# A change to a kernel

A Trainium2 kernel in Tile. Each change is traced through the code before it is run; then its result is given, and at the end why.

## The inputs

From the reference program:

~~~python
kernel_name = 'mk_adj_preln_d1_adj_256_c98efe'
def setup_inputs(seed: int = 0):
    np.random.seed(seed)
    _w = jnp.asarray
    def _rec_inputs():
        import jax
        import jax.numpy as jnp
        _gk = jax.random.key(seed)
        x = 7.22e-05 + 1 * jax.random.normal(jax.random.fold_in(_gk, 1), (32, 512, 256), jnp.float32)
        _w = (1.0 + jnp.arange(512, dtype=jnp.float32)) ** -0.5
        _w = _w / _w.mean()
        _pij = jnp.clip(0.0625 * _w[:, None] * _w[None, :], 0.0, 1.0)
        _a = jax.random.uniform(jax.random.fold_in(_gk, 2), (32, 512, 512)) < _pij
        _a = jnp.logical_or(_a, jnp.swapaxes(_a, -1, -2))
        _a = jnp.logical_or(_a, jnp.eye(512, dtype=bool))
        _af = _a.astype(jnp.float32)
        adj = _af
        return x, adj
    x, adj = _rec_inputs()
    def _L0_gnn_setup():
        import jax, jax.numpy as jnp
        import numpy as np
        from jax import lax
        DIM = 256
        EPS = 1e-05
        def _bn(h, g, b, m, v):
            scale = g / jnp.sqrt(v + EPS)
            return h * scale[None, :, None] + (b - m * scale)[None, :, None]
        def _conv1d(h, w, pad):
            return lax.conv_general_dilated(h, w, window_strides=(1,), padding=[(pad, pad)], dimension_numbers=('NCH', 'OIH', 'NCH'))
        key = jax.random.key(seed)
        ks = jax.random.split(key, 16)
        bs, n, d = (16, 2048, DIM)
        s = 0.05
        return {'x': jax.random.normal(ks[0], (bs, n, d), jnp.float32), 'mask': jnp.ones((bs, n, n), jnp.float32), 'w_se': jax.random.normal(ks[1], (3, d), jnp.float32) * s, 'b_se': jnp.zeros((3,), jnp.float32), 'conv1_w': jax.random.normal(ks[2], (d, d, 1), jnp.float32) * s, 'bn1_g': jnp.ones((d,), jnp.float32), 'bn1_b': jnp.zeros((d,), jnp.float32), 'bn1_m': jnp.zeros((d,), jnp.float32), 'bn1_v': jnp.ones((d,), jnp.float32), 'conv2_w': jax.random.normal(ks[3], (d, d, 17), jnp.float32) * s, 'bn2_g': jnp.ones((d,), jnp.float32), 'bn2_b': jnp.zeros((d,), jnp.float32), 'bn2_m': jnp.zeros((d,), jnp.float32), 'bn2_v': jnp.ones((d,), jnp.float32), 'w_msg': jax.random.normal(ks[4], (d, d), jnp.float32) * s, 'b_msg': jnp.zeros((d,), jnp.float32), 'w_ih': jax.random.normal(ks[5], (3 * d, 2 * d), jnp.float32) * s, 'b_ih': jnp.zeros((3 * d,), jnp.float32), 'w_hh': jax.random.normal(ks[6], (3 * d, d), jnp.float32) * s, 'b_hh': jnp.zeros((3 * d,), jnp.float32)}
    _L0_gnn_all = _L0_gnn_setup()
    _L0_gnn_in = {k: v for k, v in _L0_gnn_all.items() if k in ('w_se', 'b_se', 'conv1_w', 'bn1_g', 'bn1_b', 'bn1_m', 'bn1_v', 'conv2_w', 'bn2_g', 'bn2_b', 'bn2_m', 'bn2_v', 'w_msg', 'b_msg', 'w_ih', 'b_ih', 'w_hh', 'b_hh', )}
    del _L0_gnn_all
    return {
        "x": x,
        "adj": adj,
        "L0_gnn_w_se": _L0_gnn_in["w_se"],
        "L0_gnn_b_se": _L0_gnn_in["b_se"],
        "L0_gnn_conv1_w": _L0_gnn_in["conv1_w"],
        "L0_gnn_bn1_g": _L0_gnn_in["bn1_g"],
        "L0_gnn_bn1_b": _L0_gnn_in["bn1_b"],
        "L0_gnn_bn1_m": _L0_gnn_in["bn1_m"],
        "L0_gnn_bn1_v": _L0_gnn_in["bn1_v"],
        "L0_gnn_conv2_w": _L0_gnn_in["conv2_w"],
        "L0_gnn_bn2_g": _L0_gnn_in["bn2_g"],
        "L0_gnn_bn2_b": _L0_gnn_in["bn2_b"],
        "L0_gnn_bn2_m": _L0_gnn_in["bn2_m"],
        "L0_gnn_bn2_v": _L0_gnn_in["bn2_v"],
        "L0_gnn_w_msg": _L0_gnn_in["w_msg"],
        "L0_gnn_b_msg": _L0_gnn_in["b_msg"],
        "L0_gnn_w_ih": _L0_gnn_in["w_ih"],
        "L0_gnn_b_ih": _L0_gnn_in["b_ih"],
        "L0_gnn_w_hh": _L0_gnn_in["w_hh"],
        "L0_gnn_b_hh": _L0_gnn_in["b_hh"],
    }
~~~

## The kernel

This version passes the check below.

~~~python
from contextlib import ExitStack
import concourse.bass as bass
import concourse.tile as tile
from concourse import mybir
from concourse.masks import make_identity
from concourse._compat import with_exitstack
F32 = mybir.dt.float32
AF = mybir.ActivationFunctionType
ALU = mybir.AluOpType
PSUM = bass.MemoryType.PSUM
P = 128
EPS = 1e-5
TAPS = 17
PAD = 8
_VECS = [
    ("bn1_g", 2), ("bn1_b", 2), ("bn1_m", 2), ("bn1_v", 2),
    ("bn2_g", 2), ("bn2_b", 2), ("bn2_m", 2), ("bn2_v", 2),
    ("b_ih", 6), ("b_hh", 6),
]
_COL = {}
_NCOL = 0
for _n, _w in _VECS:
    _COL[_n] = _NCOL
    _NCOL += _w
from itertools import islice
G = 4
U = 29
V = U + 1
Q = 18
TURNED = 8
LEAD = 9
ORDER = (3, 0, 4, 2, 1)
GSCALE = (0.5, -0.5, -1.0 / 6.0, 1.0 / 6.0, 1.0)
@with_exitstack
def kernel_body(
    ctx: ExitStack,
    tc: tile.TileContext,
    x: bass.AP,
    adj: bass.AP,
    vecs: bass.AP,
    b_se: bass.AP,
    b_msg: bass.AP,
    w_se: bass.AP,
    w_msg: bass.AP,
    conv1_w: bass.AP,
    conv2_w: bass.AP,
    w_ih: bass.AP,
    w_hh: bass.AP,
    out: bass.AP,
):
    nc = tc.nc
    B, N, D = x.shape
    NT = N // P
    ND = D // P
    NG = B // G
    NR = ND * G
    NU = G * U
    NH = ND * NU
    NZ = 2 * NH
    RV = NR * V
    const = ctx.enter_context(tc.tile_pool(name="const", bufs=1))
    front = ctx.enter_context(tc.tile_pool(name="front", bufs=2))
    cv = ctx.enter_context(tc.tile_pool(name="cv", bufs=1))
    dram = ctx.enter_context(tc.tile_pool(name="dram", bufs=1, space=bass.MemoryType.DRAM))
    cps = ctx.enter_context(tc.tile_pool(name="cps", bufs=2, space=PSUM))
    bps = ctx.enter_context(tc.tile_pool(name="bps", bufs=1, space=PSUM))
    acc = ctx.enter_context(tc.tile_pool(name="acc", bufs=2, space=PSUM))
    gps = ctx.enter_context(tc.tile_pool(name="gps", bufs=3, space=PSUM))
    ctx.enter_context(tc.manual_schedule())
    late = None
    now = 10.0
    def elements(t):
        n = 1
        for k in t.shape[1:]:
            n *= k
        return n
    class Engine:
        def __init__(self, engine, fixed, each):
            self.engine, self.fixed, self.each, self.free = engine, fixed, each, 0.0
        def behind(self, other):
            self.free = max(self.free, other.free + 0.1)
        def __getattr__(self, name):
            def issue(*tiles, **more):
                size = max(elements(t) for t in tiles if hasattr(t, "shape"))
                self.free = max(self.free, now) + self.fixed + self.each * size
                getattr(self.engine, name)(*tiles, **more)
            return issue
    dve, act = Engine(nc.vector, 0.12, 0.00108), Engine(nc.scalar, 0.16, 0.0009)
    def matmul(ps, lhsT, rhs, **more):
        nonlocal now
        now += max(0.22, elements(ps) / 600.0)
        nc.tensor.matmul(ps, lhsT, rhs, **more)
    def turn(ps, a):
        nonlocal now
        now += 0.11
        nc.tensor.transpose(ps, a, ident)
    def matmul_sum(ps, pairs):
        for i, (lhsT, rhs) in enumerate(pairs):
            matmul(ps, lhsT, rhs, start=(i == 0), stop=(i == len(pairs) - 1))
    def bank():
        return gps.tile([P, N], F32, name="ps_g")
    LATER = []
    def later(t, f):
        LATER.append((t, f))
    def settle():
        while LATER:
            LATER.pop(0)[1]()
    XS, HT, HB, HR, HG, XN, XR = {}, {}, {}, {}, {}, {}, {}
    NORMS, NORM_AT = {}, {}
    HD = {b: dram.tile([P, ND, N], F32, name=f"hd{b}") for b in range(B)}
    ND_ = {(b, d): dram.tile([P, N], F32, name=f"nd{b}_{d}") for b in range(B) for d in range(ND)}
    begun = 0
    def fetch(b, xs=None):
        XS[b] = front.tile([P, NT, D], F32, name="x_sb", bufs=2) if xs is None else xs
        nc.sync.dma_start(XS[b], x[b].rearrange("(c p) d -> p c d", p=P))
    def load(b, xs=None):
        if b not in XS:
            fetch(b, xs)
        NORMS[b] = norm(b)
        NORM_AT[b] = now + 7.0 if b >= G else 0.0
    def load_row(b):
        HR[b] = front.tile([P, ND, N], F32, name="hT", bufs=2)
        nc.sync.dma_start(HR[b], HD[b])
    def load_graph(b):
        if b < B and b not in HG and begun > b:
            HG[b] = front.tile([P, ND, N], F32, name="hTg", bufs=1)
            nc.sync.dma_start(HG[b], HD[b])
    def load_gates(b):
        if b >= B or b in HB:
            return
        HB[b] = late.tile([P, ND, N], F32, name="hTb", bufs=2)
        nc.sync.dma_start(HB[b], HD[b])
    def load_sums(b, d):
        if b < B and (b, d) not in XN:
            XN[b, d] = late.tile([P, N], F32, name="xnb", bufs=2)
            nc.sync.dma_start(XN[b, d], ND_[b, d])
    fetch(0)
    vec = const.tile([P, _NCOL], F32)
    nc.sync.dma_start(vec, vecs)
    w1 = const.tile([P, ND, D], F32)
    nc.sync.dma_start(w1, conv1_w)
    prep_ctx = ExitStack()
    prep = prep_ctx.enter_context(tc.tile_pool(name="prep", bufs=1))
    wraw = prep.tile([P, ND, 2, 3, 3, D], F32)
    nc.gpsimd.memset(wraw[:, :, 0, 0, 0, :], 0.0)
    wflat = wraw.rearrange("p i a b c o -> p i (a b c) o")
    wmsg = const.tile([P, ND, D + 3], F32)
    nc.sync.dma_start(wmsg[:, :, :D], w_msg)
    nc.sync.dma_start(wmsg[:, :, D:], w_se)
    bmsg = const.tile([P, D + 3], F32)
    nc.sync.dma_start(bmsg[:, :D], b_msg.to_broadcast([P, D]))
    nc.sync.dma_start(bmsg[:, D:], b_se.rearrange("k o -> o k").to_broadcast([P, 3]))
    ident = const.tile([P, P], F32)
    make_identity(nc, ident)
    mhalf = const.tile([P, 4], F32)
    nc.gpsimd.memset(mhalf, -0.5)
    def rsqrt(dst, var):
        n = dst.shape[-1]
        t = front.tile([P, 4], F32, name="veps")
        dve.tensor_scalar(t[:, :n], var, EPS, None, op0=ALU.add)
        nc.gpsimd.tensor_tensor(dst, t[:, :n], mhalf[:, :n], op=ALU.pow)
    def bn_affine(name):
        g, bb, m, v = (vec[:, _COL[f"{name}_{k}"] : _COL[f"{name}_{k}"] + ND] for k in "gbmv")
        sc = const.tile([P, ND], F32, name=f"{name}_scale")
        sh = const.tile([P, ND], F32, name=f"{name}_shift")
        rs = front.tile([P, ND], F32, name="bn_rs")
        rsqrt(rs, v)
        dve.tensor_tensor(sc, g, rs, op=ALU.mult)
        t = front.tile([P, ND], F32, name="bn_t")
        dve.tensor_tensor(t, m, sc, op=ALU.mult)
        dve.tensor_tensor(sh, bb, t, op=ALU.subtract)
        return sc, sh
    h1 = const.tile([P, Q, NR, V], F32)
    for q, v in ((slice(0, LEAD), slice(0, 1)), (slice(Q - 1, Q), slice(V - 2, V - 1)), (slice(0, Q), slice(V - 1, V))):
        nc.gpsimd.memset(h1[:, q, :, v], 0.0)
    class Graphs:
        def __init__(self):
            self.masks, self.asked = {}, 0
            self.aug = front.tile([P, NT, 5], F32, name="aug", bufs=1)
            self.augr = front.tile([P, NT, 4, 32], F32, name="augr", bufs=1)
            self.augl = front.tile([P, NT, 32], F32, name="augl", bufs=1)
            nc.gpsimd.memset(self.aug, 1.0)
            nc.gpsimd.memset(self.augr, 0.0)
            nc.gpsimd.memset(self.augl, -1.0)
            self.left = front.tile([P, P], F32, name="left", bufs=1)
            self.right = front.tile([P, N], F32, name="right", bufs=1)
        def ask(self, more):
            for k in range(self.asked, min(self.asked + more, NT * B)):
                b, c = k // NT, k % NT
                m = self.masks[b, c] = front.tile([P, N], F32, name="m_sb", bufs=3)
                rows = adj[b].rearrange("(k i) m -> i k m", i=32)
                if b < TURNED:
                    nc.sync.dma_start(m, adj[b, c * P : (c + 1) * P, :])
                for g in range(P // 32 if b >= TURNED else 0):
                    at = c * P + 32 * g
                    nc.sync.dma_start(
                        m[32 * g : 32 * g + 32, :].rearrange("i (k j) -> i k j", j=32),
                        rows[:, :, at : at + 32],
                    )
                self.asked = k + 1
    gr = Graphs()
    def norm(b):
        xs = XS[b]
        st = front.tile([P, NT, 6], F32, name="st")
        mv = front.tile([P, NT, 2], F32, name="mv")
        for c in range(NT):
            dve.bn_stats(st[:, c, :], xs[:, c, :])
            dve.bn_aggr(mv[:, c, :], st[:, c, :])
            if c % 2:
                yield 0.0
        rstd = front.tile([P, NT], F32, name="rstd")
        rsqrt(rstd, mv[:, :, 1])
        yield dve.free + 1.5
        shift = front.tile([P, NT], F32, name="shift")
        dve.scalar_tensor_tensor(
            shift, mv[:, :, 0], -1.0, rstd, op0=ALU.mult, op1=ALU.mult
        )
        yield dve.free + 0.2
        for c in range(NT):
            act.activation(
                xs[:, c, :], xs[:, c, :], AF.Identity, bias=shift[:, c : c + 1],
                scale=rstd[:, c : c + 1],
            )
            if c % 2:
                yield act.free + 0.2
    def norm_some(b):
        if now < NORM_AT[b]:
            return False
        NORM_AT[b] = next(NORMS[b], NORM_AT[b])
        if NORMS[b].gi_frame is None:
            del NORMS[b]
        return True
    def norm_t(b, d):
        xn = XS[b]
        if d == 0:
            HT[b] = front.tile([P, ND, N], F32, name="hT", bufs=2)
        ps = bank()
        for c in range(NT):
            turn(ps[:, c * P : (c + 1) * P], xn[:, c, d * P : (d + 1) * P])
        act.activation(HT[b][:, d, :], ps, AF.Relu)
        if d == ND - 1:
            XS.pop(b)
            nc.scalar.dma_start(HD[b], HT[b])
    def conv1(b, o):
        hT = HT[b] if b < G else HR[b]
        ps = bank()
        matmul_sum(ps, [(w1[:, i, o * P : (o + 1) * P], hT[:, i, :]) for i in range(ND)])
        r, h = o * G + b % G, V - 2
        blocks = ps[:, : Q * h].rearrange("p (v q) -> p q v", q=Q)
        for dst, src in (
            (h1[:, LEAD:, r, :h], blocks[:, :LEAD, :]),
            (h1[:, :LEAD, r, 1 : h + 1], blocks[:, LEAD:, :]),
            (h1[:, LEAD : LEAD + N - Q * h, r, h], ps[:, Q * h :]),
        ):
            act.activation(
                dst, src, AF.Relu, bias=bn1_sh[:, o : o + 1], scale=bn1_sc[:, o : o + 1],
            )
    def fives(src, n, new):
        flat = src.rearrange("p q e -> p (q e)")
        def get(k, some=n):
            return src[:, k : k + 3 * some - 2 : 3, :]
        def sub(dst, a, b):
            some = n if a < 3 else n - 1
            dve.tensor_tensor(dst[:, :some, :], get(a, some), get(b, some), op=ALU.subtract)
            if a > 2:
                at = [src[:, 3 * n - 3 + b, :], flat[:, (b - 3) * RV + 1 : (b - 2) * RV + 1]]
                dve.tensor_tensor(
                    dst[:, some, :], flat[:, (a - 3) * RV + 1 : (a - 2) * RV + 1], at[b > 2],
                    op=ALU.subtract,
                )
        def less2(dst, a, b):
            dve.scalar_tensor_tensor(dst, a, -2.0, b, op0=ALU.mult, op1=ALU.add)
        d1 = new()
        sub(d1, 3, 1)
        yield d1
        for a, b in ((2, 0), (4, 2)):
            t = new()
            sub(t, a, b)
            yield None
            if b == 0:
                less2(t, t, d1)
            else:
                less2(t, d1, t)
            yield t
        f2 = new()
        sub(f2, 3, 2)
        yield None
        t = new()
        sub(t, 2, 1)
        yield None
        less2(t, t, f2)
        yield t
        less2(f2, get(1), f2)
        yield f2
    def operands():
        for x1 in fives(
            h1.rearrange("p q r v -> p q (r v)"), 6,
            lambda: cv.tile([P, 6, RV], F32, name="x1", bufs=3),
        ):
            yield None
            if x1 is not None:
                yield from fives(x1, 2, lambda: cv.tile([P, 2, RV], F32, name="x2", bufs=6))
    def ends(x2):
        xd = cv.tile([P, 2, RV], F32, name="xd", bufs=2)
        d0 = x2[:, 0, :]
        d02 = bass.AP(d0.tensor, d0.offset, [d0.ap[0], (1, 2), (1, RV)])
        dve.tensor_tensor(
            xd, d02, x2[:, 1:2, :].to_broadcast([P, 2, RV]), op=ALU.subtract
        )
        return xd
    WD = [dram.tile([P, 3, ND, D], F32, name=f"wd{n}") for n in range(25)]
    def taps_of(get, new, inplace):
        t = new()
        dve.scalar_tensor_tensor(t, get(1), 2.0, get(0), op0=ALU.mult, op1=ALU.add)
        dve.scalar_tensor_tensor(t, get(2), 4.0, t, op0=ALU.mult, op1=ALU.add)
        yield t
        yield get(0)
        yield get(2)
        t = new()
        dve.tensor_tensor(t, get(0), get(1), op=ALU.subtract)
        dve.tensor_tensor(t, t, get(2), op=ALU.add)
        yield t
        s = t if inplace else new()
        dve.scalar_tensor_tensor(s, get(1), 2.0, t, op0=ALU.mult, op1=ALU.add)
        yield s
    WS, W_AT = [], []
    def new_w():
        return cv.tile([P, 3, ND, D], F32, name="w", bufs=3)
    def weights_first():
        outer = [
            taps_of(
                lambda k, i=i: wraw[:, i, :, :, k, :],
                lambda i=i: prep.tile([P, 2, 3, D], F32, name=f"g{i}", bufs=1),
                True,
            )
            for i in range(ND)
        ]
        for j1 in ORDER:
            g = []
            for o in outer:
                g.append(next(o))
                yield 0.0
            inner = [
                taps_of(
                    lambda k, i=i: g[i][:, :, k, :],
                    lambda i=i: prep.tile([P, 2, D], F32, name=f"gg{i}", bufs=2),
                    False,
                )
                for i in range(ND)
            ]
            for j2 in ORDER:
                gg = []
                for i in range(ND):
                    gg.append(next(inner[i]))
                    yield 0.0
                yield dve.free + 0.1
                w = new_w()
                for i in range(ND):
                    act.activation(
                        w[:, :2, i, :], gg[i], AF.Copy, scale=GSCALE[j1] * GSCALE[j2]
                    )
                nc.scalar.dma_start(WD[len(WS)][:, :2], w[:, :2])
                WS.append(w)
                W_AT.append(act.free + 0.2)
                yield 0.0
    def weights_again(m):
        w = new_w()
        k = 2 if m < 50 else 3
        nc.sync.dma_start(w[:, :k], WD[m % 25][:, :k])
        WS.append(w)
        W_AT.append(now + 6.0)
    def third_weight(m):
        w = WS[m]
        dve.tensor_tensor(w[:, 2], w[:, 0], w[:, 1], op=ALU.add)
        nc.gpsimd.dma_start(WD[m % 25][:, 2], w[:, 2])
    SUMS = []
    def sum_all():
        while SUMS:
            SUMS.pop(0)()
        settle()
    def summed(g):
        y = None
        def add(dst, a, b, op=ALU.add):
            SUMS.append(lambda: dve.tensor_tensor(dst, a, b, op=op))
        def copy(dst, src, scale):
            SUMS.append(lambda: later(
                dve.free + 0.1, lambda: act.activation(dst, src, AF.Copy, scale=scale)
            ))
        def more(dst, a, k, b, op=ALU.add):
            SUMS.append(
                lambda: dve.scalar_tensor_tensor(dst, a, k, b, op0=ALU.mult, op1=op)
            )
        def both(dst, got):
            ps, mid = got
            if mid is None:
                act.activation(dst, ps, AF.Copy)
                return
            dve.tensor_tensor(
                dst.rearrange("p (h n) -> p h n", h=2), ps.rearrange("p (h n) -> p h n", h=2),
                mid[:, None, :].to_broadcast([P, 2, NH]), op=ALU.add,
            )
        for j1 in ORDER:
            got = yield
            n3 = cv.tile([P, NZ], F32, name="n", bufs=3)
            both(n3, got)
            got = yield
            sum_all()
            z = cv.tile([P, 3, NZ], F32, name="z")
            zends = z[:, 0:3:2, :]
            both(z[:, 0, :], got)
            add(z[:, 0, :], z[:, 0, :], n3)
            got = yield
            both(z[:, 2, :], got)
            more(z[:, 2, :], n3, 4.0, z[:, 2, :])
            got = yield
            n2 = cv.tile([P, NZ], F32, name="n", bufs=3)
            both(n2, got)
            got = yield
            n1 = cv.tile([P, NZ], F32, name="n1")
            both(n1, got)
            add(n2, n1, n2, ALU.subtract)
            more(n1, n1, 2.0, n2, ALU.subtract)
            add(zends, zends, n1[:, None, :].to_broadcast([P, 2, NZ]))
            more(z[:, 1, :], n3, 2.0, n2)
            if j1 == 3:
                y = cv.tile([P, 3, 3, NZ], F32, name="y")
                copy(y[:, :, 0], z, 1.0)
                copy(y[:, :, 1], z, 2.0)
                copy(y[:, :, 2], z, 4.0)
            elif j1 in (0, 4):
                add(y[:, :, j1 // 2], y[:, :, j1 // 2], z)
            else:
                for f in range(3):
                    add(y[:, :, f], y[:, :, f], z, ALU.subtract if (f, j1) == (1, 2) else ALU.add)
        SUMS.append(lambda: EVAC.extend(
            (y, b, o) for b in range(g * G, (g + 1) * G) for o in range(ND)
        ))
        yield
    EVAC = []
    def evacuate():
        y, b, o = EVAC[0]
        if b >= G and b - G not in gated or act.free > now + 0.3:
            return False
        EVAC.pop(0)
        act.behind(dve)
        if o == 0:
            XC[b] = late.tile([P, ND, Q * U], F32, name="xconv", bufs=4)
        c = o * NU + b % G * U
        act.activation(
            XC[b][:, o, :].rearrange("p (u h k) -> p k h u", h=2, k=9),
            y.rearrange("p e f (h n) -> p (e f) h n", h=2)[:, :, :, c : c + U],
            AF.Identity, bias=bn2_sh[:, o : o + 1], scale=bn2_sc[:, o : o + 1],
        )
        if o == ND - 1:
            evacuated[b] = act.free + 0.2
        return True
    AHEAD = 3
    XC, evacuated, gated = {}, {}, set()
    X2, X_AT, XD = [], [], {}
    at_product = 0
    freed, made, made_at = -1, 0, 0.0
    def all_operands():
        for _ in range(NG):
            yield from operands()
    xs = all_operands()
    def operand_some():
        nonlocal freed
        if len(X2) >= min(at_product + 1 + AHEAD, 25 * NG) or len(X2) >= 25 * made:
            return False
        if len(X2) == 25 * (made - 1) and now < made_at:
            return False
        got = next(xs)
        if got is not None:
            X2.append(got)
            X_AT.append(dve.free + 0.2)
            if len(X2) % 25 == 21:
                freed = len(X2) // 25
        return True
    prepare, prepare_at = weights_first(), 16.0
    def prepare_some():
        nonlocal prepare_at
        if len(WS) >= 25 or len(WS) >= at_product + 3 or now < prepare_at:
            return False
        prepare_at = next(prepare)
        return True
    def convolution():
        nonlocal at_product
        def sides(t, first=0):
            return t.rearrange("p (r v) -> p r v", v=V)[:, :, first : first + U]
        def product(ps, *terms):
            for o in range(ND):
                matmul_sum(
                    ps[:, o * NU : (o + 1) * NU].rearrange("p (b u) -> p b u", u=U),
                    [
                        (w[:, k, i, o * P : (o + 1) * P], rows[:, i * G : (i + 1) * G, :])
                        for k, rows in terms
                        for i in range(ND)
                    ],
                )
        for g in range(NG):
            sums = summed(g)
            next(sums)
            done = None
            for n in range(25):
                at_product = m = 25 * g + n
                if n == 5:
                    yield lambda: not EVAC
                while 25 <= len(WS) < min(m + 3, 25 * NG):
                    weights_again(len(WS))
                if m == 24:
                    late_pools()
                yield lambda: len(X2) > m and len(WS) > m
                if 25 <= m + 1 < 50:
                    third_weight(m + 1)
                for k in (m, m + 1):
                    if 25 <= k < len(X2) and k not in XD:
                        XD[k] = ends(X2[k])
                        X_AT[k] = dve.free + 0.2
                yield max(X_AT[m], W_AT[m])
                w, x2 = WS[m], X2[m]
                ps = cps.tile([P, N], F32, name="ps_c")[:, :NZ]
                if g == 0:
                    d0, d1, d2 = sides(x2[:, 0, :]), sides(x2[:, 1, :]), sides(x2[:, 0, :], 1)
                    product(ps[:, :NH], (0, d0), (1, d1))
                    if done is not None:
                        sums.send(done)
                    yield now
                    product(ps[:, NH:], (0, d1), (1, d2))
                    mid = None
                else:
                    psb = bps.tile([P, N], F32, name="ps_b")[:, :NH]
                    product(psb, (2, sides(x2[:, 1, :])))
                    mid = cv.tile([P, NH], F32, name="mid", bufs=2)
                    act.activation(mid, psb, AF.Copy)
                    if done is not None:
                        sums.send(done)
                    yield now
                    for k in range(2):
                        product(ps[:, k * NH : (k + 1) * NH], (k, sides(XD[m][:, k, :])))
                    del XD[m]
                WS[m] = X2[m] = None
                done = ps, mid
                at_product = m + 1
                yield now
            sums.send(done)
    def late_pools():
        nonlocal late, wih, whh
        prep_ctx.close()
        late = ctx.enter_context(tc.tile_pool(name="late", bufs=1))
        whh = late.tile([P, ND, 3 * D], F32, name="whh")
        wih = late.tile([P, 2 * ND, 3 * D], F32, name="wih")
        nc.sync.dma_start(whh, w_hh)
        nc.sync.dma_start(wih, w_ih)
    wih = whh = None
    def messages(b, msg, c):
        ps = bank()[:, : D + 3]
        matmul_sum(ps, [(HG[b][:, i, c * P : (c + 1) * P], wmsg[:, i, :]) for i in range(ND)])
        dve.tensor_tensor(msg[:, c, :], ps[:, :D], bmsg[:, :D], op=ALU.add)
        dve.tensor_tensor(gr.aug[:, c, :3], ps[:, D:], bmsg[:, D:], op=ALU.add)
        if c % 2:
            m = msg[:, c - 1 : c + 1, :]
            later(dve.free + 0.1, lambda: act.activation(m, m, AF.Relu))
    def factors():
        aug, augl = gr.aug, gr.augl
        sq = front.tile([P, NT, 3], F32, name="sq")
        dve.tensor_tensor(sq, aug[:, :, :3], aug[:, :, :3], op=ALU.mult)
        dve.tensor_reduce(aug[:, :, 4:5], sq, axis=mybir.AxisListType.X, op=ALU.add)
        dve.tensor_scalar(augl[:, :, :3], aug[:, :, :3], 2.0, None, op0=ALU.mult)
        dve.tensor_scalar(augl[:, :, 3:4], aug[:, :, 4:5], -1.0, None, op0=ALU.mult)
        dve.tensor_copy(
            gr.augr[:, :, :, :5], aug[:, :, None, :].to_broadcast([P, NT, 4, 5])
        )
    def factors_t():
        ps = bank()
        turn(ps[:, :P], gr.augl.rearrange("p c k -> p (c k)"))
        act.activation(gr.left, ps[:, :P], AF.Copy)
        ps = bank()
        for c in range(NT):
            turn(ps[:, c * P : (c + 1) * P], gr.augr[:, c].rearrange("p r k -> p (r k)"))
        act.activation(gr.right, ps, AF.Copy)
    def kernel_exp(at):
        nonlocal now
        pss = [bps.tile([P, N], F32, name="ps_b"), bank(), bank(), bank()]
        for c in range(NT):
            k = slice(32 * c, 32 * c + 5)
            nc.tensor.matmul(
                pss[c], gr.left[k, :], gr.right[k, :], start=True, stop=True,
                tile_position=(32 * c, 0),
            )
        now += 1.15
        for c in range(NT):
            act.activation(at[:, c, :], pss[c], AF.Exp)
    def masked(b, at, c):
        if b < TURNED:
            m, ps = gr.masks.pop((b, c)), bank()
            for k in range(NT):
                turn(ps[:, k * P : (k + 1) * P], m[:, k * P : (k + 1) * P])
            part = at[:, :, c * P : (c + 1) * P]
            dve.tensor_tensor(part, ps.rearrange("p (k n) -> p k n", k=NT), part, op=ALU.mult)
            gr.ask(1)
            return
        dve.transpose(gr.right, gr.masks.pop((b, c)))
        dve.tensor_tensor(at[:, c, :], gr.right, at[:, c, :], op=ALU.mult)
        gr.ask(1)
    def gather(b, msg, at, d):
        ps = bank()
        matmul_sum(ps, [(msg[:, c, d * P : (d + 1) * P], at[:, c, :]) for c in range(NT)])
        act.activation(gr.right, ps, AF.Copy)
        nc.scalar.dma_start(ND_[b, d], gr.right)
    def finish(b, o_sb, c):
        ps = bank()
        for j in range(2):
            for d in range(ND):
                at = (j * ND + d) * P
                turn(ps[:, at : at + P], o_sb[:, d, (c + j) * P : (c + j + 1) * P])
        y = XR.pop((b, c))
        dve.tensor_tensor(y, ps.rearrange("p (j d) -> p j d", j=2), y, op=ALU.add)
        nc.sync.dma_start(out[b].rearrange("(c p) d -> p c d", p=P)[:, c : c + 2, :], y)
    def load_res(b):
        for c in range(0, NT, 2):
            XR[b, c] = late.tile([P, 2, D], F32, name="res", bufs=2)
            nc.sync.dma_start(XR[b, c], x[b].rearrange("(c p) d -> p c d", p=P)[:, c : c + 2, :])
    def begin(b):
        nonlocal begun
        yield lambda: b not in NORMS
        yield NORM_AT[b]
        for d in range(ND):
            norm_t(b, d)
            if d == ND - 1:
                begun = b + 1
                later_b = b + 4 if b < 2 else b + 2 if b >= G else B
                if later_b < B:
                    load(later_b)
            yield now
    def rows(b):
        nonlocal made, made_at
        for o in range(ND):
            conv1(b, o)
            if o == ND - 1 and b % G == G - 1:
                made, made_at = b // G + 1, act.free + 0.2
            yield now
        HT.pop(b, None)
    def graph(b):
        yield lambda: begun > b
        if b not in HG:
            load_graph(b)
            yield now + 9.0
        msg = front.tile([P, NT, D], F32, name="msg", bufs=1)
        for c in range(NT):
            messages(b, msg, c)
            yield now
        factors()
        load_graph(b + 1)
        yield dve.free + 0.2
        factors_t()
        if b < 1:
            yield lambda: begun >= G
        yield act.free + 0.3
        at = front.tile([P, NT, N], F32, name="at", bufs=1)
        kernel_exp(at)
        yield act.free + 0.2
        for n in range(NT):
            masked(b, at, n)
            if n < NT - 1:
                yield dve.free - 0.4
        settle()
        yield dve.free + 0.2
        for d in range(ND):
            gather(b, msg, at, d)
            yield now
    def gates(b):
        load_gates(b)
        load_sums(b, 0)
        load_sums(b, 1)
        hT = HB[b]
        o_sb = late.tile([P, ND, N], F32, name="o_sb")
        x_in = []
        def cols(o, g):
            return slice(g * D + o * P, g * D + (o + 1) * P)
        def products(ps, o, g, first, last, of, then=None):
            sources = ((whh, 0), (wih, 0), (wih, ND))
            for k in range(first, last):
                w, at = sources[k]
                for i in range(ND):
                    matmul(
                        ps, w[:, at + i, cols(o, g)], hT[:, i, :] if k == 0 else x_in[2 * k - 2 + i],
                        start=(k == of[0] and i == 0), stop=(k == of[1] and i == ND - 1),
                    )
                if k == last - 1 and then is not None:
                    then()
                yield now
        def residual():
            xconv = XC.pop(b)[:, :, :N]
            dve.tensor_tensor(xconv, xconv, hT, op=ALU.add)
            yield dve.free + 0.1
            act.activation(xconv, xconv, AF.Relu)
            x_in.extend([xconv[:, i, :] for i in range(ND)] + [XN[b, d] for d in range(ND)])
        def mix_last(r, z, o):
            t = o_sb[:, o, :]
            dve.tensor_tensor(t, hT[:, o, :], r, op=ALU.subtract)
            dve.tensor_tensor(t, z, t, op=ALU.mult)
            dve.tensor_tensor(t, r, t, op=ALU.add)
            if o == ND - 1:
                unfinished[b] = o_sb
                load_res(b)
                load_sums(b + 1, 0)
                load_sums(b + 1, 1)
        for o in range(ND):
            r = z = None
            def reset():
                nonlocal r
                settle()
                r = late.tile([P, N], F32, name="r")
                act.activation(r, ps_r, AF.Sigmoid, bias=brz[:, o : o + 1])
            def reset_hidden():
                dve.scalar_tensor_tensor(
                    r, ps_h, vec[:, _COL["b_hh"] + 2 * ND + o : _COL["b_hh"] + 2 * ND + o + 1], r,
                    op0=ALU.add, op1=ALU.mult,
                )
            def update():
                nonlocal z
                z = late.tile([P, N], F32, name="z")
                act.activation(z, ps_z, AF.Sigmoid, bias=brz[:, ND + o : ND + o + 1])
            def mix():
                dve.tensor_tensor(r, ps_n, r, op=ALU.add)
                later(dve.free + 0.1, lambda r=r, o=o: act.activation(
                    r, r, AF.Tanh,
                    bias=vec[:, _COL["b_ih"] + 2 * ND + o : _COL["b_ih"] + 2 * ND + o + 1],
                ))
                later(dve.free + 1.0, lambda r=r, z=z, o=o: mix_last(r, z, o))
            ps_r = acc.tile([P, N], F32, name="ps_acc")
            if o == 0:
                yield lambda: b in evacuated
                yield evacuated[b]
                yield from residual()
                yield from products(ps_r, o, 0, 0, 1, (0, 2))
                yield act.free + 0.2
            else:
                yield from products(ps_r, o, 0, 0, 1, (0, 2))
            yield from products(ps_r, o, 0, 1, 3, (0, 2), reset)
            ps_h = acc.tile([P, N], F32, name="ps_acc")
            yield from products(ps_h, o, 2, 0, 1, (0, 0), reset_hidden)
            ps_z = acc.tile([P, N], F32, name="ps_acc")
            yield from products(ps_z, o, 1, 0, 3, (0, 2), update)
            if o == 0:
                load_gates(b + 1)
            ps_n = acc.tile([P, N], F32, name="ps_acc")
            yield from products(ps_n, o, 2, 1, 3, (1, 2), mix)
        gated.add(b)
    unfinished = {}
    def all_finishes():
        for b in range(B):
            yield lambda: b in unfinished
            yield max(dve.free, now + 6.0)
            for c in range(0, NT, 2):
                finish(b, unfinished[b], c)
                yield now
    bn1_sc, bn1_sh = bn_affine("bn1")
    bn2_sc, bn2_sh = bn_affine("bn2")
    brz = const.tile([P, 2 * ND], F32)
    dve.tensor_tensor(
        brz, vec[:, _COL["b_ih"] : _COL["b_ih"] + 2 * ND], vec[:, _COL["b_hh"] : _COL["b_hh"] + 2 * ND],
        op=ALU.add,
    )
    turn_of = 0
    def sum_some():
        if not SUMS:
            return False
        SUMS.pop(0)()
        return True
    def norm_ahead(early=0.45):
        for b in list(NORMS):
            if (b < G or clock["conv"] >= (b - G) / G - early) and norm_some(b):
                return True
        return False
    def background():
        nonlocal turn_of
        if norm_ahead(0.25):
            return True
        near = at_product + 2
        if len(X2) < near and operand_some() or len(WS) < near and prepare_some() or sum_some():
            return True
        for _ in range(3):
            turn_of += 1
            if (operand_some, norm_ahead, prepare_some)[turn_of % 3]():
                return True
        return False
    def fill():
        while LATER and LATER[0][0] <= now:
            LATER.pop(0)[1]()
        if EVAC:
            evacuate()
        while dve.free < now + 0.5 and background():
            pass
    def all_graphs():
        for b in range(B):
            yield from graph(b)
    def all_begins():
        for b in range(G, B):
            yield lambda: b in XS and not rows_wait
            yield from begin(b)
    rows_wait = False
    def all_rows():
        nonlocal rows_wait
        for b in range(B):
            if b < G:
                yield from begin(b)
                yield act.free + 0.2
            else:
                yield lambda: freed >= b // G - 1 and begun > b
                rows_wait = True
                load_row(b)
                yield now + 6.0
            yield from rows(b)
            rows_wait = False
    def all_gates():
        yield lambda: late is not None
        for b in range(B):
            yield from gates(b)
    streams = {
        "finish": (all_finishes(), 1e9, -2.0),
        "rows": (all_rows(), 1e9, -2.0),
        "begins": (all_begins(), 4.2, -0.15),
        "graphs": (all_graphs(), 49.0, 0.0),
        "conv": (convolution(), 66.0, 0.0),
        "gates": (all_gates(), 125.0, 1.2),
    }
    clock = {name: at for name, (_, _, at) in streams.items()}
    ready = {name: 0.0 for name in streams}
    hold = {name: None for name in streams}
    load(0)
    load(1)
    spare = front.tile([P, NT, N], F32, name="at", bufs=1).rearrange("p c (k d) -> p (c k) d", d=D)
    for b in (2, 3):
        load(b, spare[:, (b - 2) * NT : (b - 1) * NT, :])
    for k0, k1 in ((0, 9), (9, TAPS)):
        for c in range(ND):
            nc.sync.dma_start(wflat[:, c, k0 + 1 : k1 + 1, :], conv2_w[:, c, k0:k1, :])
    gr.ask(3)
    while streams:
        names = [k for k in streams if hold[k] is None or hold[k]()]
        able = [k for k in names if ready[k] <= now]
        if not able:
            now += 0.25
            assert now < 1e4
            fill()
            continue
        name = min(able, key=lambda k: clock[k])
        hold[name], began = None, now
        got = next(streams[name][0], None)
        if got is None:
            del streams[name]
        elif callable(got):
            hold[name] = got
        else:
            ready[name] = got
        if name == "conv":
            clock[name] = at_product / 25 - max(0, at_product - 25 * (NG - 1)) * 0.004
        elif got is not None:
            clock[name] += (now - began) / streams[name][1]
        fill()
_OUT = ((32, 512, 256), "float32")
_L = "L0_gnn_"
def _rows(a):
    import numpy as _np
    a = _np.asarray(a)
    return _np.ascontiguousarray(a.reshape((-1, P) + a.shape[1:]).swapaxes(0, 1))
def kernel(**inputs):
    import numpy as _np
    import concourse.bacc as _bacc
    import concourse.tile as _tile
    from concourse import mybir as _mybir
    from concourse.bass_utils import run_bass_kernel_spmd as _run
    given = {k: _np.asarray(v) for k, v in inputs.items()}
    par = {k[len(_L):]: v for k, v in given.items() if k.startswith(_L)}
    sent = {
        "x": given["x"],
        "adj": given["adj"],
        "vecs": _np.concatenate([par[n].reshape(-1, P).T for n, _ in _VECS], axis=1),
        "b_se": par["b_se"].reshape(3, 1),
        "b_msg": par["b_msg"].reshape(1, -1),
        "w_se": _rows(par["w_se"].T),
        "w_msg": _rows(par["w_msg"].T),
        "conv1_w": _rows(par["conv1_w"][:, :, 0].T),
        "conv2_w": _rows(par["conv2_w"].transpose(1, 2, 0)),
        "w_ih": _rows(par["w_ih"].T),
        "w_hh": _rows(par["w_hh"].T),
    }
    nc = _bacc.Bacc("TRN2", target_bir_lowering=False, num_devices=1)
    arrays, args = {}, []
    for name, a in sent.items():
        a = _np.ascontiguousarray(a)
        arrays[f"in_{name}_dram"] = a
        args.append(nc.dram_tensor(f"in_{name}_dram", a.shape, _mybir.dt.from_np(a.dtype), kind="ExternalInput").ap())
    shape, dtype = _OUT
    args.append(nc.dram_tensor("out_0_dram", shape, _mybir.dt.from_np(_np.dtype(dtype)), kind="ExternalOutput").ap())
    with _tile.TileContext(nc) as tc:
        kernel_body(tc, *args)
    r = _run(nc, [arrays], core_ids=[0])
    return r.results[0]["out_0_dram"]
~~~

## The check

Each version is built for the chip and then run in the instruction-level simulator with its race detector on. The run must end, and the outputs must be finite and agree with the reference within bounds. A version can fail by a data race, a semaphore race, a deadlock, NaN or inf, wrong values, a read of memory that it has not written, or a refusal by the build. The simulator fills memory that was never written with NaN and refuses most reads of bytes that still belong to an earlier tile. Tile gives a tile its slot at its first write; tiles of one tag take their slots in the order in which the code first writes them, while other ready work may be reordered; a deadlock over slots is found when the kernel is built. The race detector takes semaphore waits and drains, with what follows from them, as order. Queue order serves between TensorE's matmuls and transposes, except in the row-tile case below; on another engine it does not order a compute instruction's write after an earlier compute instruction's read, whatever the distance. It also counts as data races, when nothing orders them, two engines on one PSUM bank and 32-partition quadrant, reads included; two matmuls from different row tiles of one tiling mode into one bank and quadrant; and two Pool instructions in which different Q7 cores both read or both write the same 16 partitions, the cores being counted from each operand's start partition. A wait on an engine's compute instruction covers its earlier compute instructions. Most reads of SBUF or PSUM bytes last written under another tensor's name are refused, padding included.

## Change 1, to the kernel above

~~~diff
--- before.py
+++ after.py
@@ -69,6 +69,7 @@
     ctx.enter_context(tc.manual_schedule())
     late = None
     now = 10.0
+    LAG = 0.6
     def elements(t):
         n = 1
         for k in t.shape[1:]:
@@ -102,6 +103,7 @@
     LATER = []
     def later(t, f):
         LATER.append((t, f))
+        LATER.sort(key=lambda e: e[0])
     def settle():
         while LATER:
             LATER.pop(0)[1]()
@@ -222,7 +224,7 @@
                 scale=rstd[:, c : c + 1],
             )
             if c % 2:
-                yield act.free + 0.2
+                yield act.free + LAG
     def norm_some(b):
         if now < NORM_AT[b]:
             return False
@@ -361,7 +363,7 @@
                     )
                 nc.scalar.dma_start(WD[len(WS)][:, :2], w[:, :2])
                 WS.append(w)
-                W_AT.append(act.free + 0.2)
+                W_AT.append(act.free + LAG)
                 yield 0.0
     def weights_again(m):
         w = new_w()
@@ -369,10 +371,15 @@
         nc.sync.dma_start(w[:, :k], WD[m % 25][:, :k])
         WS.append(w)
         W_AT.append(now + 6.0)
+    thirds = set()
     def third_weight(m):
+        if m in thirds:
+            return
+        thirds.add(m)
         w = WS[m]
         dve.tensor_tensor(w[:, 2], w[:, 0], w[:, 1], op=ALU.add)
         nc.gpsimd.dma_start(WD[m % 25][:, 2], w[:, 2])
+        W_AT[m] = dve.free + LAG
     SUMS = []
     def sum_all():
         while SUMS:
@@ -433,16 +440,15 @@
                 for f in range(3):
                     add(y[:, :, f], y[:, :, f], z, ALU.subtract if (f, j1) == (1, 2) else ALU.add)
         SUMS.append(lambda: EVAC.extend(
-            (y, b, o) for b in range(g * G, (g + 1) * G) for o in range(ND)
+            (dve.free + 0.3, y, b, o) for b in range(g * G, (g + 1) * G) for o in range(ND)
         ))
         yield
     EVAC = []
     def evacuate():
-        y, b, o = EVAC[0]
-        if b >= G and b - G not in gated or act.free > now + 0.3:
+        t, y, b, o = EVAC[0]
+        if now < t or b >= G and b - G not in gated or act.free > now + 0.3:
             return False
         EVAC.pop(0)
-        act.behind(dve)
         if o == 0:
             XC[b] = late.tile([P, ND, Q * U], F32, name="xconv", bufs=4)
         c = o * NU + b % G * U
@@ -452,7 +458,7 @@
             AF.Identity, bias=bn2_sh[:, o : o + 1], scale=bn2_sc[:, o : o + 1],
         )
         if o == ND - 1:
-            evacuated[b] = act.free + 0.2
+            evacuated[b] = act.free + LAG
         return True
     AHEAD = 3
     XC, evacuated, gated = {}, {}, set()
@@ -472,7 +478,7 @@
         got = next(xs)
         if got is not None:
             X2.append(got)
-            X_AT.append(dve.free + 0.2)
+            X_AT.append(dve.free + LAG)
             if len(X2) % 25 == 21:
                 freed = len(X2) // 25
         return True
@@ -510,13 +516,16 @@
                 if m == 24:
                     late_pools()
                 yield lambda: len(X2) > m and len(WS) > m
-                if 25 <= m + 1 < 50:
+                if 25 <= m + 1 < 50 and W_AT[m + 1] <= now:
                     third_weight(m + 1)
                 for k in (m, m + 1):
                     if 25 <= k < len(X2) and k not in XD:
                         XD[k] = ends(X2[k])
-                        X_AT[k] = dve.free + 0.2
+                        X_AT[k] = dve.free + LAG
                 yield max(X_AT[m], W_AT[m])
+                if 25 <= m < 50:
+                    third_weight(m)
+                    yield W_AT[m]
                 w, x2 = WS[m], X2[m]
                 ps = cps.tile([P, N], F32, name="ps_c")[:, :NZ]
                 if g == 0:
@@ -559,7 +568,7 @@
         dve.tensor_tensor(gr.aug[:, c, :3], ps[:, D:], bmsg[:, D:], op=ALU.add)
         if c % 2:
             m = msg[:, c - 1 : c + 1, :]
-            later(dve.free + 0.1, lambda: act.activation(m, m, AF.Relu))
+            later(dve.free + 0.3, lambda: act.activation(m, m, AF.Relu))
     def factors():
         aug, augl = gr.aug, gr.augl
         sq = front.tile([P, NT, 3], F32, name="sq")
@@ -605,8 +614,9 @@
     def gather(b, msg, at, d):
         ps = bank()
         matmul_sum(ps, [(msg[:, c, d * P : (d + 1) * P], at[:, c, :]) for c in range(NT)])
-        act.activation(gr.right, ps, AF.Copy)
-        nc.scalar.dma_start(ND_[b, d], gr.right)
+        sums = gr.right if d == 0 else at[:, 0, :]
+        act.activation(sums, ps, AF.Copy)
+        nc.scalar.dma_start(ND_[b, d], sums)
     def finish(b, o_sb, c):
         ps = bank()
         for j in range(2):
@@ -617,7 +627,7 @@
         dve.tensor_tensor(y, ps.rearrange("p (j d) -> p j d", j=2), y, op=ALU.add)
         nc.sync.dma_start(out[b].rearrange("(c p) d -> p c d", p=P)[:, c : c + 2, :], y)
     def load_res(b):
-        for c in range(0, NT, 2):
+        for c in range(0, NT if b < B else 0, 2):
             XR[b, c] = late.tile([P, 2, D], F32, name="res", bufs=2)
             nc.sync.dma_start(XR[b, c], x[b].rearrange("(c p) d -> p c d", p=P)[:, c : c + 2, :])
     def begin(b):
@@ -637,7 +647,7 @@
         for o in range(ND):
             conv1(b, o)
             if o == ND - 1 and b % G == G - 1:
-                made, made_at = b // G + 1, act.free + 0.2
+                made, made_at = b // G + 1, act.free + LAG
             yield now
         HT.pop(b, None)
     def graph(b):
@@ -651,20 +661,20 @@
             yield now
         factors()
         load_graph(b + 1)
-        yield dve.free + 0.2
+        yield dve.free + LAG
         factors_t()
         if b < 1:
             yield lambda: begun >= G
-        yield act.free + 0.3
+        yield act.free + LAG
         at = front.tile([P, NT, N], F32, name="at", bufs=1)
         kernel_exp(at)
-        yield act.free + 0.2
+        yield act.free + 0.3
         for n in range(NT):
             masked(b, at, n)
             if n < NT - 1:
-                yield dve.free - 0.4
+                yield dve.free - 0.2
         settle()
-        yield dve.free + 0.2
+        yield dve.free + LAG
         for d in range(ND):
             gather(b, msg, at, d)
             yield now
@@ -692,9 +702,15 @@
         def residual():
             xconv = XC.pop(b)[:, :, :N]
             dve.tensor_tensor(xconv, xconv, hT, op=ALU.add)
-            yield dve.free + 0.1
+            yield dve.free + 0.3
             act.activation(xconv, xconv, AF.Relu)
             x_in.extend([xconv[:, i, :] for i in range(ND)] + [XN[b, d] for d in range(ND)])
+        def mix_next(r, z, o):
+            act.activation(
+                r, r, AF.Tanh,
+                bias=vec[:, _COL["b_ih"] + 2 * ND + o : _COL["b_ih"] + 2 * ND + o + 1],
+            )
+            later(act.free + 0.3, lambda: mix_last(r, z, o))
         def mix_last(r, z, o):
             t = o_sb[:, o, :]
             dve.tensor_tensor(t, hT[:, o, :], r, op=ALU.subtract)
@@ -702,9 +718,6 @@
             dve.tensor_tensor(t, r, t, op=ALU.add)
             if o == ND - 1:
                 unfinished[b] = o_sb
-                load_res(b)
-                load_sums(b + 1, 0)
-                load_sums(b + 1, 1)
         for o in range(ND):
             r = z = None
             def reset():
@@ -723,18 +736,17 @@
                 act.activation(z, ps_z, AF.Sigmoid, bias=brz[:, ND + o : ND + o + 1])
             def mix():
                 dve.tensor_tensor(r, ps_n, r, op=ALU.add)
-                later(dve.free + 0.1, lambda r=r, o=o: act.activation(
-                    r, r, AF.Tanh,
-                    bias=vec[:, _COL["b_ih"] + 2 * ND + o : _COL["b_ih"] + 2 * ND + o + 1],
-                ))
-                later(dve.free + 1.0, lambda r=r, z=z, o=o: mix_last(r, z, o))
+                later(dve.free + 0.3, lambda r=r, z=z, o=o: mix_next(r, z, o))
+                if o == ND - 1:
+                    load_sums(b + 1, 0)
+                    load_sums(b + 1, 1)
             ps_r = acc.tile([P, N], F32, name="ps_acc")
             if o == 0:
                 yield lambda: b in evacuated
                 yield evacuated[b]
                 yield from residual()
                 yield from products(ps_r, o, 0, 0, 1, (0, 2))
-                yield act.free + 0.2
+                yield act.free + LAG
             else:
                 yield from products(ps_r, o, 0, 0, 1, (0, 2))
             yield from products(ps_r, o, 0, 1, 3, (0, 2), reset)
@@ -751,10 +763,11 @@
     def all_finishes():
         for b in range(B):
             yield lambda: b in unfinished
-            yield max(dve.free, now + 6.0)
+            yield dve.free + LAG
             for c in range(0, NT, 2):
                 finish(b, unfinished[b], c)
                 yield now
+            load_res(b + 1)
     bn1_sc, bn1_sh = bn_affine("bn1")
     bn2_sc, bn2_sh = bn_affine("bn2")
     brz = const.tile([P, 2 * ND], F32)
@@ -769,7 +782,7 @@
         SUMS.pop(0)()
         return True
     def norm_ahead(early=0.45):
-        for b in list(NORMS):
+        for b in list(NORMS)[:2]:
             if (b < G or clock["conv"] >= (b - G) / G - early) and norm_some(b):
                 return True
         return False
@@ -790,7 +803,7 @@
             LATER.pop(0)[1]()
         if EVAC:
             evacuate()
-        while dve.free < now + 0.5 and background():
+        while dve.free < now + 1.5 and background():
             pass
     def all_graphs():
         for b in range(B):
@@ -805,7 +818,7 @@
         for b in range(B):
             if b < G:
                 yield from begin(b)
-                yield act.free + 0.2
+                yield act.free + LAG
             else:
                 yield lambda: freed >= b // G - 1 and begun > b
                 rows_wait = True
@@ -815,6 +828,7 @@
             rows_wait = False
     def all_gates():
         yield lambda: late is not None
+        load_res(0)
         for b in range(B):
             yield from gates(b)
     streams = {
@@ -823,7 +837,7 @@
         "begins": (all_begins(), 4.2, -0.15),
         "graphs": (all_graphs(), 49.0, 0.0),
         "conv": (convolution(), 66.0, 0.0),
-        "gates": (all_gates(), 125.0, 1.2),
+        "gates": (all_gates(), 125.0, 1.25),
     }
     clock = {name: at for name, (_, _, at) in streams.items()}
     ready = {name: 0.0 for name in streams}
~~~

### Trace

**Step 1. The diff, in order.**
- `LAG = 0.6` is new; most waits of 0.2 on `act.free` or `dve.free` become `LAG`. These change only the host-side clock that picks issue order.
- `later` sorts `LATER` by time.
- `third_weight` runs once per m through `thirds`, and sets `W_AT[m]`. It touches tag `w` and `WD[..][:, 2]`.
- `EVAC` entries carry a time, and `act.behind(dve)` goes. Buffers are `y` and `xconv`.
- `convolution` may defer `third_weight(m + 1)` to trip m + 1.
- `gather` stages d = 1 in `at[:, 0, :]` instead of `gr.right`.
- `load_res` and `load_sums` move (tags `res`, `xnb`); `mix_next` issues the Tanh and then queues `mix_last`.
- `all_finishes` waits `dve.free + LAG`, not `now + 6.0`.
- `list(NORMS)[:2]`, the 1.5 look-ahead in `fill`, and the gates clock of 1.25.

**Step 2. What can go wrong.** Under `manual_schedule`, instructions stay in trace order and Tile supplies the semaphores. The faults to look for first are then these: a read traced before its write, a slot claimed before the old tile's last reader is traced, or a Python error.

**Step 3. Sorted `LATER`.** Does any dependent pair swap? The three `y` copies read `z` and write disjoint parts, so their order is free. The first add into `y` (j1 = 0) is executed only after the `sum_all()` in j1 = 0, which ends in `settle()`. `mix_last` is queued only from inside `mix_next`, so the Tanh is always first. `settle` loops `while LATER`, so it also catches the entry appended during the loop. The sort key is the time alone, so functions are never compared.

**Step 4. `r`, `z`, `o_sb` (one slot each).** For o = 1, `reset()` calls `settle()` before the new `r`, so the old `r` and `z` have had their last reads traced. `update()` comes later still. `mix` binds `r=r, z=z, o=o`. `o_sb` of b + 1 is first written by its `mix_last` for o = 0, after 18 matmuls of about 0.85, or 15 time units. `mix_last(b, 1)` is forced at the latest by `reset()` of b + 1, after about 5 units. The finish stream has the lowest clock and waits `dve.free + 0.6`, with `dve.free` a few units ahead at most. Both `finish` calls therefore precede the next write by several units. For b = 31 the idle branch advances `now` and calls `fill()`, which drains `LATER` and sets `unfinished[31]`.

**Step 5. `res`.** `load_res(0)` runs once `late` exists, before `gates(0)`. It makes XR[0,0] and XR[0,2] in two slots. `finish(0, ..)` pops both, and `load_res(1)` follows the second, so each slot's last reader (the output DMA) is already traced. At b = 31 the range is empty through `NT if b < B else 0`.

**Step 6. `load_sums(b + 1)` in `mix`.** `then()` is called after the last matmul of `ps_n`, so every read of XN[b, d] has been traced and the two `xnb` slots are reusable. Is ND_[b+1] written by then? No hold enforces it. A graph costs about 3.5 + 0.5 + 1.2 + 1.8 + 6.8 = 13.8 units for b < 8, or 0.28 of clock, and 0.25 later. Gates cost 36 matmuls, 31 units, 0.25 of clock, from 1.25. For b + 1 = 8 the graph ends near 2.5 while the load is near 3.25. At the first trip, graph 1 ends near 0.56 against 1.5. While the conv stream is held, `begins` only needs conv ≥ (b − 4)/4 − 0.45, which is met for these b. The lead holds.

**Step 7. `gather`.** For d = 1 the four matmuls read `at[:, 0..3, :]` into `ps`. The activation then writes `at[:, 0, :]` from `ps`, which is complete only after those matmuls. No later read of the masked values exists. The shape is [128, 512] on both sides. The next `at` tile waits for the DMA. `gr.right` for d = 0 is next written by the next graph, a tracked write after read.

**Step 8. Third weights.** At m = 24, `weights_again` makes 25 and 26 if `len(WS)` is 25. `W_AT[25] = now + 6.0`, so the third may be deferred. At m = 25, after the wait, `third_weight(25)` writes w[:, 2] before the product reads `(2, ...)`, and `WS[25]` is not yet None. At m = 49 only `third_weight(49)` can run. Round three reads WD[0][:, :3] at m = 48, and its third part was stored by m = 25. Each n of 0..24 is stored once.
Can `W_AT[m + 1]` at m = 24 be out of range? Only if weight 24 is missing at the start of trip 24. During trip 23 `near` is 25, which gives `prepare_some` priority, and two half products take about 3.5 units against about 1.3 of DVE work. The longer look-ahead makes it earlier. This also covers `prep_ctx.close()`.

**Step 9. Slots of `w`, `x2`, `xd`.** New `w` n needs n < at_product + 3, so w[n − 3] is finished. `x2` allocates at most index at_product + 4, reusing index at_product − 2 of six slots (one swap inside a five, still finished). XD holds m and m + 1 only, which fits two slots. The 1.5 look-ahead changes none of these guards.

**Step 10. EVAC and `y`.** The final lambda runs by the `sum_all()` reached in trip 2 of the next group. At n = 5, `not EVAC` therefore really means evacuated, before the next `y` copy. Evacuation of group g − 1 needs group g − 2 gated; those gates need no conv progress, so the hold ends. XC has 4 slots and b − 4 is gated.

**Step 11. Norms.** With two at most in progress, tags `st`, `mv`, `rstd` and `shift` with two slots fit; the older is tried first and finishes first. Could HT[5] claim the `hT` slot of HT[3] before `conv1(3)`? Norm 5 starts only after norm 3 ends and needs more than 6 units (statistics, 1.5, four activations, two lags). `conv1(3)` comes about 3 units after, in the top-priority stream. No cycle forms.

**Step 12. Weighing.** No new instruction has an illegal operand, and pool sizes are unchanged. The riskiest new access is the read of ND_[b+1] moved into `mix`, closed by the clocks that keep graphs about a group ahead. Second is `at[:, 0, :]` as staging, closed by `ps` depending on all its readers. Residual doubt lies in the host-clock timings. The forecast is a pass.

Verdict before the run: it passes the check (chance of passing: 87 in 100).

### Result

The version passed the check. It also gave the right result on a Trainium2 chip.

## Why change 1 passed

A near version deadlocked:

~~~text
DeadlockException: Deadlock detected!
Tile mv_303 (needed by I-305, InstBNStatsAggregate from kernel.py::87) is waiting for a slot of tag 'mv' (without tag= or offset=, a tile's tag is its name) of pool 'front' (bufs=2); all of that tag's slots are held by mv_275, mv_289.
Tile x_sb_373 (needed by I-374, InstDMACopy from kernel.py::117) is waiting for a slot of tag 'x_sb' (without tag= or offset=, a tile's tag is its name) of pool 'front' (bufs=2); all of that tag's slots are held by x_sb_176, x_sb_259.
If the tiles on a line above must be live at the same time, raise bufs= for their tag or give some of them another tag.
  line 911, in kernel: with _tile.TileContext(nc) as tc:
~~~

From that version to this one:

~~~diff
--- before.py
+++ after.py
@@ -783,5 +783,5 @@
         return True
     def norm_ahead(early=0.45):
-        for b in list(NORMS):
+        for b in list(NORMS)[:2]:
             if (b < G or clock["conv"] >= (b - G) / G - early) and norm_some(b):
                 return True
~~~

The place most likely to break is the group of first norms. Four are loaded at once: b = 0 and 1 in the two `x_sb` slots, b = 2 and 3 in the two halves of `spare`. Each norm is a generator that pauses between `bn_aggr` and its last read of `mv`, at `yield dve.free + 1.5`. `fill` now runs background work while `dve.free < now + 1.5`, formerly 0.5, so a paused norm more readily lets another start. Tag `mv` has `bufs=2`.

`for b in list(NORMS)[:2]` keeps every norm but the two oldest from starting. A third `mv` is therefore first written only after one of those norms has been traced to its end.

The near version walks all of NORMS, and its message shows the result: `mv_303`, needed by a `BNStatsAggregate`, waits while `mv_275` and `mv_289` hold both slots. Likely these are norm 2 against norms 0 and 1. The third aggregate sits in the Vector queue ahead of the `shift` instructions that would free a slot, and `manual_schedule` keeps that order. The `x_sb_373` line likely follows from this: the load for b = 4 needs a slot whose norm cannot finish.

The rule comes from the message and the checker's slot rule: a tile takes its slot at its first write, and a cycle over slots is refused at build.

The trace in hindsight. The forecast was right, and step 11 holds the deciding fact: "With two at most in progress, tags `st`, `mv`, `rstd` and `shift` with two slots fit". It does not say that the wider look-ahead in `fill` lets more norms start, nor that norms 2 and 3 are ready from the outset through `spare`. Step 12 put the greatest risk on the moved read of `ND_[b+1]` instead.



Steps 4, 6, 8 and 11 rest on estimates of the host clock. The pass settles them for this build: `o_sb`, the `ND_` read, the index in `W_AT[m + 1]` and the `hT` slots all held. The separate chip run also gave the right result.

To carry over. When a hand-ordered schedule gets a wider look-ahead, count how many paused generators can each hold a tile of one tag, compare that with `bufs`, and find the line that caps it.
